# A change to a kernel

A Trainium2 kernel in raw Bass. Each change is traced through the code before it is run; then its result is given, and at the end why.

## The inputs

From the reference program:

~~~python
kernel_name = 'mk_seq_preln_d2_jaxref_r8_2044e9'
~~~

The reference program's inputs, by name, type and shape:

~~~text
L0_attn_hidden_states: float32 [8, 256, 128]
L0_attn_W_qkv: float32 [2048, 128]
L0_attn_conv_w: float32 [2048, 1, 4]
L0_attn_W_z: float32 [1024, 128]
L0_attn_W_b: float32 [16, 128]
L0_attn_W_a: float32 [16, 128]
L0_attn_dt_bias: float32 [16]
L0_attn_A_log: float32 [16]
L0_attn_norm_weight: float32 [64]
L0_attn_W_out: float32 [128, 1024]
L0_ffn_gate_w: float32 [8, 128]
L0_ffn_gate_b: float32 [8]
L0_ffn_w1: float32 [8, 128, 176]
L0_ffn_b1: float32 [8, 176]
L0_ffn_w3: float32 [8, 128, 176]
L0_ffn_b3: float32 [8, 176]
L0_ffn_w2: float32 [8, 176, 128]
L0_ffn_b2: float32 [8, 128]
L0_ffn_sw1: float32 [128, 176]
L0_ffn_sb1: float32 [176]
L0_ffn_sw3: float32 [128, 176]
L0_ffn_sb3: float32 [176]
L0_ffn_sw2: float32 [176, 128]
L0_ffn_sb2: float32 [128]
L1_attn_ln1_g: float32 [128]
L1_attn_ln1_b: float32 [128]
L1_attn_ln2_g: float32 [128]
L1_attn_ln2_b: float32 [128]
L1_attn_Wqkv: float32 [128, 384]
L1_attn_Wo: float32 [128, 128]
L1_attn_W1: float32 [128, 512]
L1_attn_b1: float32 [512]
L1_attn_W2: float32 [512, 128]
L1_attn_b2: float32 [128]
L1_ffn_shared_up: float32 [1, 128, 512]
L1_ffn_shared_down: float32 [1, 512, 128]
L1_ffn_routed_up: float32 [8, 128, 512]
L1_ffn_routed_down: float32 [8, 512, 128]
L1_ffn_router_w: float32 [128, 8]
~~~

## The kernel

This version passes the check below. Parts that the changes do not touch are left out, as marked.

~~~python
from contextlib import ExitStack
import numpy as np
import concourse.bass as bass
from concourse import mybir
F32 = mybir.dt.float32
BF16 = mybir.dt.bfloat16
ALU = mybir.AluOpType
ACT = mybir.ActivationFunctionType
X_AXIS = mybir.AxisListType.X
XY_AXIS = mybir.AxisListType.XY
P = 128
SEQS, SEQ = 8, 256
CH = SEQ // P
PAIRS, G = SEQS // 2, 2 * CH
KH, VH, DH = 8, 16, 64
QK_TILES, V_TILES = 4, 8
MIX = 2 * QK_TILES + V_TILES
NP = MIX // 2
TAPS = 4
BATCH = 4
NB = VH // BATCH
BLOCK = 32
QUADS = P // BLOCK
HEADS = CH * VH
# ... lines 25 to 32 left out
C_ID, C_UPTO, C_BEYOND = 0, 128, 256
# ... lines 34 to 81 left out
        self.engine, self.sem, self.seq, self.per_seq, self.n = engine, sem, seq, per_seq, 0
    def did(self, instruction):
        self.n += 1
        instruction.then_inc(self.sem, 1)
    def settle(self, but=0):
        if self.n > but:
            self.engine.wait_ge(self.sem, self.seq * self.per_seq + self.n - but)
def program(nc, t, out):
    with ExitStack() as ctx:
# ... lines 91 to 95 left out
        ident, upto, beyond = con[:, C_ID:C_ID + P], con[:, C_UPTO:C_UPTO + P], con[:, C_BEYOND:C_BEYOND + P]
# ... lines 97 to 126 left out
        arena = sb("arena", [P, ARENA])
        taken = {1: 0, 2: AT_REST}
        def carve(phase, shape, at=None):
            n = int(np.prod(shape))
            if at is None:
                at = taken[phase]
            taken[phase] = max(taken[phase], at + n)
            assert at + n <= ARENA
            names = "abcd"[:len(shape)]
            v = arena[:, at:at + n]
            if len(shape) == 1:
                return v
            return v.rearrange(f"p ({' '.join(names)}) -> p {' '.join(names)}", **dict(zip(names[1:], shape[1:])))
# ... lines 140 to 145 left out
        xs64 = carve(1, [HEADS, DH])
# ... lines 147 to 158 left out
        assert taken[1] == AT_REST
        w_z = carve(1, [VH * DH])
# ... lines 161 to 167 stand in the diff
        pre = sb("pre", [P, CH, 2 * VH])
        sp_s = sb("sp_s", [P, CH, 2 * VH])
# ... lines 170 to 175 left out
        dm = [carve(1, [HEADS, P]) for _ in range(2)]
        um = carve(1, [HEADS, P])
        k_tok = carve(1, [QK_TILES, P])
        v_tok = carve(1, [CH, VH, DH])
        eps = carve(1, [VH, DH])
        w_eps = carve(1, [VH, DH])
# ... lines 182 to 188 stand in the diff
        o_rstd = sb("o_rstd", [P, VH])
        hzT = w_eps[:, :, :].rearrange("p (m a) d -> p m (a d)", a=2)
# ... lines 191 to 226 left out
        ps = ctx.enter_context(nc.psum_tensor("ps", [P, 8, 512], F32))
        names = (
# ... lines 229 to 233 left out
            "conv_done qk_silu v_silu z_psum z_done gam_psum gam_ready "
            "ktok_psum ktok_ready vtok_psum vtok_ready gm_ready sum_psum dm_ready kk_psum at_ready pt_ready "
            "w1_in atc_ready t2_ready tt_ready uc_ready um_blocks a32_psum x32_ready b32_psum u32_ready a64_psum x64_ready "
            "b64_psum u64_ready e_psum e_ready we_ready s_psum s_ready o_psum hz_ready hz_sq o_var o_rstd_ready "
            "merged hn_ready ks_psum r_ready qs_psum qs_done hzT_psum hzT_ready y_psum "
# ... lines 239 to 247 left out
        def after(engine, name, count):
            if count > 0:
# ... lines 250 to 255 stand in the diff
            return ap.unsqueeze(2).to_broadcast([ap.shape[0], ap.shape[1], n])
        def over_last3(ap, n):
# ... lines 258 to 262 left out
        def conv_tile(f, m):
            return mix_qk[f % 2][:, m, :] if m < 2 * QK_TILES else mix_v[:, m - 2 * QK_TILES, :]
        def khead(k):
            return k % QK_TILES, DH * (k // QK_TILES)
        @block.sync
        def _(sp):
# ... lines 269 to 272 left out
            sp.dma_start(w_z, t["w_z"]).then_inc(s["w_a_in"], 16)
            sp.dma_start(w_out[:, :, :], t["w_out"]).then_inc(s["w_a_in"], 16)
            sp.dma_start(x_in[:, :, :], tokens(t["x"], 0)).then_inc(s["x_loaded"], 16)
            for it in range(-2, SEQS):
                has_i, has_n, has_f = stages(it)
                if has_f and it + 3 < SEQS:
                    sp.wait_ge(s["d_h_ready"], it + 3)
                    sp.dma_start(x_ln[:, :, :], tokens(t["x"], it + 3)).then_inc(s["ln_loaded"], 16)
                if has_i:
                    sp.wait_ge(s["x_updated"], CH * (it + 1))
                    sp.dma_start(tokens(out, it), x_res[:, :, :]).then_inc(s["x1_stored"], 16)
                    if it + 1 < SEQS:
                        sp.dma_start(x_in[:, :, :], tokens(t["x"], it + 1)).then_inc(s["x_loaded"], 16)
                if it + 2 == SEQS - 1:
                    sp.wait_ge(s["mix_psum"], NP * SEQS)
                    sp.dma_start(w1, t["w1"]).then_inc(s["w1_in"], 16)
                if it + 1 == SEQS - 1:
                    sp.wait_ge(s["b64_psum"], 4 * SEQS)
                    sp.wait_ge(s["um_blocks"], QUADS * SEQS)
# ... lines 292 to 299 left out
            sp.wait_ge(s["x1_stored"], 16 * SEQS)
# ... lines 301 to 310 left out
        def _(pool):
# ... lines 312 to 320 left out
            pool.dma_start(w2r[DH:DH + H1R, 1:E:2, :], t["w2r"][DH:DH + H1R, 0:E // 2, :]).then_inc(s["w_b_in"], 16)
# ... lines 322 to 333 left out
            pool.tensor_scalar(w_out[:, :, :], w_out[:, :, :], norm_w[:, 0:1], None, ALU.mult)\
# ... lines 335 to 340 left out
            def masked_decays(n, k):
                c, b = k // NB, k % NB
                if k == 0:
                    pool.wait_ge(s["logdec_ready"], n + 1)
                    after(pool, "uc_ready", n)
                if k == 2:
                    after(pool, "b32_psum", 2 * n)
                if k >= NB:
                    pool.wait_ge(s["sum_psum"], CH * NB * n + k - NB + 1)
                pool.tensor_tensor(gm[k % NB].rearrange("p (h n) -> p h n", h=BATCH), over_heads(upto, BATCH),
                                   over_last(log_decay[n % 2][:, c, BATCH * b:BATCH * (b + 1)], P), ALU.mult)\
                    .then_inc(s["gm_ready"], 1)
            def weighted(i, b):
                pool.wait_ge(s["e_ready"], 4 * i + b // 2 + 1)
                hs = slice(BATCH * b, BATCH * (b + 1))
                pool.tensor_tensor(w_eps[:, hs, :], eps[:, hs, :], over_last(ends[i % 2][:, 1, hs], DH), ALU.mult)\
                    .then_inc(s["we_ready"], 1)
            def root_of_squares(i, c):
                pool.wait_ge(s["o_var"], CH * i + c + 1)
                pool.tensor_tensor(o_rstd[:, :], ssq[:, :], half_power[:, 0:VH], ALU.pow).then_inc(s["o_rstd_ready"], 1)
            for it in range(-2, SEQS):
                has_i, has_n, has_f = stages(it)
# ... lines 363 to 370 stand in the diff
                        weighted(i, b)
                if has_n:
                    for k in range(5, CH * NB):
                        masked_decays(n, k)
                if has_i:
# ... lines 376 to 382 stand in the diff
                pool.wait_ge(s["ln_var"], i * N_LN + k + 1)
                pool.tensor_tensor(rstd[:, lo:hi], var_eps[:, lo:hi], half_power[:, lo:hi], ALU.pow)\
                    .then_inc(s["ln_rstd"], 1)
            def pair_layers(it, more):
# ... lines 387 to 390 left out
                me.did(pool.tensor_tensor(x2[:, :, :], x2[:, :, :], xp[:, :, :], ALU.add))
                me.settle()
                pool.tensor_tensor(x2[:, :, :], x2[:, :, :], over_heads(a_b2[:, :], G), ALU.add)\
# ... lines 394 to 396 left out
                pool.tensor_tensor(x2[:, :, :], x2[:, :, :], h_tok[:, :, :], ALU.add).then_inc(s["h_pool"], 1)
# ... lines 398 to 408 left out
        def _(act):
# ... lines 410 to 412 left out
            for j in range(2):
                act.dma_start(norm_w[DH * j:DH * (j + 1), :], t["norm_weight"].rearrange("(d a) -> d a", a=1))\
# ... lines 415 to 424 left out
            def turned_norm(f):
                act.wait_ge(s["d_hT_psum"], f + 1)
                after(act, "z_psum", 4 * (f - 2))
                act.activation(hT3[:, f % 3, :], ps[:, 3, 0:SEQ], ACT.Copy).then_inc(s["d_hT_ready"], 1)
            def exponentials(f):
                act.wait_ge(s["exp_in_ready"], f + 1)
                after(act, "logdec_ready", f)
                act.activation(exp_out[:, :, :], exp_in[:, :, :], ACT.Exp).then_inc(s["exp_done"], 1)
            def decay_matrix(n, k):
                c, b = k // NB, k % NB
                if b == 0:
                    after(act, "o_psum", 4 * (n - 2) + 2 * (c + 1))
                act.wait_ge(s["sum_psum"], CH * NB * n + k + 1)
                for h in range(BATCH):
                    v = BATCH * b + h
                    ins = act.activation(dm[n % 2][:, BATCH * k + h, :], ps[:, k % 2, h * P:(h + 1) * P], ACT.Exp,
                                         bias=log_beta[n % 2][:, c, v:v + 1])
                ins.then_inc(s["dm_ready"], 1)
            def chunk_ends(n):
                act.wait_ge(s["gam_psum"], n + 1)
                after(act, "qs_done", 2 * (n - 1))
                after(act, "we_ready", NB * (n - 1))
                act.activation(ends[n % 2][:, :, :], ps[:, 3, 0:2 * VH].rearrange("p (a h) -> p a h", a=2), ACT.Exp)\
                    .then_inc(s["gam_ready"], 1)
            def seed(f, p):
                act.wait_ge(s["mix_psum"], NP * f + p + 1)
                if p == 0:
                    after(act, "qs_psum", 2 * (f - 1))
                if p == QK_TILES:
                    after(act, "vtok_psum", 4 * f)
# ... lines 455 to 458 left out
            def silu(f, p):
                act.wait_ge(s["conv_done"], NP * f + p + 1)
                if p < QK_TILES:
                    both = mix_qk[f % 2][:, 2 * p:2 * p + 2, :]
                else:
                    both = mix_v[:, 2 * p - 2 * QK_TILES:2 * p - 2 * QK_TILES + 2, :]
                act.activation(both, both, ACT.Silu).then_inc(s["qk_silu" if p < QK_TILES else "v_silu"], 1)
            def v_tokens(n, c, j):
                act.wait_ge(s["vtok_psum"], 4 * n + 2 * c + j + 1)
                after(act, "e_psum", 4 * n)
                act.activation(v_tok[:, c, 8 * j:8 * (j + 1), :], ps[:, 3 + j, :].rearrange("p (a b) -> p a b", b=DH),
                               ACT.Copy).then_inc(s["vtok_ready"], 1)
            def k_tokens(n):
                act.wait_ge(s["ktok_psum"], n + 1)
                after(act, "s_psum", n)
                act.activation(k_tok[:, :, :], ps[:, 3, :].rearrange("p (a b) -> p a b", b=P), ACT.Copy)\
                    .then_inc(s["ktok_ready"], 1)
            def diagonal_blocks(n, c):
                hs = slice(VH * c, VH * (c + 1))
                act.wait_ge(s["at_ready"], CH * NB * n + NB * (c + 1))
                after(act, "b32_psum", 2 * n)
                after(act, "um_blocks", QUADS * n)
                for q in range(QUADS):
                    r = slice(BLOCK * q, BLOCK * (q + 1))
                    act.activation(atc[r, hs, :], at[r, hs, r], ACT.Copy).then_inc(s["atc_ready"], 1)
            def solved32(n, c):
                act.wait_ge(s["a32_psum"], 2 * n + c + 1)
                after(act, "b32_psum", 2 * n)
                act.wait_ge(s["sum_psum"], CH * NB * (n + 1))
# ... lines 488 to 493 left out
            def unit_blocks(n, q):
                act.wait_ge(s["uc_ready"], n + 1)
                after(act, "e_psum", 4 * n)
                r = slice(BLOCK * q, BLOCK * (q + 1))
                act.activation(um[r, :, r], uc[r, :, :], ACT.Copy, scale=-1.0).then_inc(s["um_blocks"], 1)
            def merged32(n, c):
                hs = slice(VH * c, VH * (c + 1))
                act.wait_ge(s["b32_psum"], 2 * n + c + 1)
                after(act, "e_psum", 4 * n)
                src = ps[:, LEVEL32[c], :].rearrange("p (h d) -> p h d", d=BLOCK)
                act.wait_ge(s["t2_ready"], n + 1)
                act.activation(tt[32:64, hs, 0:32], src[32:64], ACT.Copy)
                act.activation(um[64:96, hs, 96:128], src[64:96], ACT.Copy, scale=-1.0)
                act.activation(um[0:32, hs, 32:64], src[0:32], ACT.Copy, scale=-1.0).then_inc(s["u32_ready"], 1)
            def solved64(n, c, g):
# ... lines 509 to 514 stand in the diff
                hs = slice(VH * c + 8 * g, VH * c + 8 * (g + 1))
                act.wait_ge(s["b64_psum"], 4 * n + 2 * c + g + 1)
                act.activation(um[0:64, hs, 64:128], ps[0:64, MERGE64[2 * c + g], :].rearrange("p (h d) -> p h d", d=DH), ACT.Copy)\
                    .then_inc(s["u64_ready"], 1)
            def solutions(i, c):
                if c == 0:
                    after(act, "o_psum", 4 * i)
                else:
                    act.wait_ge(s["o_psum"], 4 * i + 2)
                    act.wait_ge(s["we_ready"], NB * (i + 1))
                for g in range(2):
                    act.wait_ge(s["e_psum"], 4 * i + 2 * c + g + 1)
                    act.activation(eps[:, 8 * g:8 * (g + 1), :], ps[:, 5 + g, :].rearrange("p (a b) -> p a b", b=DH), ACT.Copy)\
# ... lines 528 to 536 stand in the diff
                after(act, "qs_psum", 2 * i)
                act.activation(state[:, :, :], ps[:, 6, :].rearrange("p (a b) -> p a b", b=P), ACT.Copy)\
                    .then_inc(s["s_ready"], 1)
# ... lines 540 to 546 stand in the diff
                    act.wait_ge(s["r_ready"], 2 * (i + 1))
                else:
                    act.wait_ge(s["y_psum"], CH * i + 1)
                act.activation(hzT[:, 4 * j:4 * (j + 1), :], ps[:, (6 if c == 0 else 5 + j), :].rearrange("p (a b) -> p a b", b=P),
                               ACT.Copy).then_inc(s["hzT_ready"], 1)
# ... lines 552 to 579 stand in the diff
                if has_n:
                    diagonal_blocks(n, 1)
# ... lines 582 to 587 stand in the diff
                    k_tokens(n)
                if has_f:
                    for p in range(5):
                        seed(f, p)
                if has_i:
                    turned_heads(i, 0, 0)
# ... lines 594 to 599 stand in the diff
                    merged32(n, 0)
                    merged32(n, 1)
# ... lines 602 to 605 left out
                if has_f:
# ... lines 607 to 613 left out
                if has_f:
# ... lines 615 to 618 left out
                if has_f:
                    silu(f, 0)
                    silu(f, 1)
                    seed(f, 7)
                if has_n:
                    merged64(n, 1, 1)
# ... lines 625 to 645 stand in the diff
            def pair_layers(it, more):
                def transpose_out(k, gb=None):
# ... lines 648 to 663 left out
                for k, i in enumerate(UP_ORDER):
# ... lines 665 to 667 left out
                    if k % 2 == 1:
                        act.wait_ge(s["prod_ready"], it * UP0 + k + 1)
                        act.activation(hid0[:, i - 1:i + 1, :], prod[(k // 2) % 2], ACT.Silu)\
# ... lines 671 to 721 left out
        def _(pe):
# ... lines 723 to 727 left out
            for bank in LEVEL32:
                for h in range(BATCH):
                    pe.transpose(ps[:, bank, h * P:(h + 1) * P], ident, ident)
# ... lines 731 to 737 stand in the diff
            def beta_decay(f):
                pe.wait_ge(s["d_hT_ready"], f + 1)
                after(pe, "conv_done", NP * f)
                for c in range(CH):
                    mm = pe.matmul(ps[:, 4, 32 * c:32 * (c + 1)], hT3[:, f % 3, c * P:(c + 1) * P], w_ba[:, :],
                                   start=True, stop=True)
                mm.then_inc(s["ba_psum"], 1)
# ... lines 745 to 764 stand in the diff
                    pe.wait_ge(s["conv_done"], NP * f + p - 1)
                elif not has_n:
                    pe.wait_ge(s["exp_in_ready"], f + 1)
                elif p < 2:
                    pe.wait_ge(s["dm_ready"], CH * NB * n + p + 7)
                elif p == 2:
                    pe.wait_ge(s["pt_ready"], CH * NB * (n + 1))
                elif p == 3:
                    pe.wait_ge(s["vtok_ready"], 4 * (n + 1))
                else:
                    pe.wait_ge(s["ktok_ready"], n + 1)
                for j in range(2):
                    m = 2 * p + j
                    mm = pe.matmul(ps[:, PAIR_BANK[p], j * SEQ:(j + 1) * SEQ], w_mix[:, m * P:(m + 1) * P], hT3[:, f % 3, :],
                                   start=True, stop=True)
                mm.then_inc(s["mix_psum"], 1)
            def decay_sums(n, k):
                if k < 2:
                    pe.wait_ge(s["conv_done"], NP * n + k + 1)
                else:
                    pe.wait_ge(s["dm_ready"], CH * NB * n + k - 1)
                pe.matmul(ps[:, k % 2, :].rearrange("p (h n) -> p h n", h=BATCH), causal_bf[:, 0, :],
                          over_heads(ident_bf[:, :], BATCH), start=True, stop=False, skip_group_check=True)
                pe.wait_ge(s["gm_ready"], CH * NB * n + k + 1)
                pe.matmul(ps[:, k % 2, :], beyond, gm[k % NB], start=False, stop=True, skip_group_check=True)\
                    .then_inc(s["sum_psum"], 1)
            def key_products(n, k):
                c, b = k // NB, k % NB
                cs = slice(c * P, (c + 1) * P)
                if k == 0:
                    pe.wait_ge(s["qk_silu"], QK_TILES * (n + 1))
                    pe.wait_ge(s["conv_done"], NP * n + 3)
                else:
                    pe.wait_ge(s["pt_ready"], CH * NB * n + k)
                for g in range(2):
                    m, r = khead(2 * b + g)
                    mm = pe.matmul(ps[:, 2, 2 * P * g:2 * P * (g + 1)].rearrange("p (q n) -> p q n", q=2),
                                   mix_qk[n % 2][r:r + DH, QK_TILES + m, cs], mix_qk[n % 2][r:r + DH, m::QK_TILES, cs],
                                   start=True, stop=True)
                mm.then_inc(s["kk_psum"], 1)
            def v_tokens(n, f, c, j, has_f):
                if c == 0 and j == 0:
                    pe.wait_ge(s["v_silu"], (NP - QK_TILES) * (n + 1))
                    pe.wait_ge(s["gam_ready"], n + 1)
                elif c == 0:
                    if has_f:
# ... lines 811 to 813 left out
                for m in range(4):
                    mm = pe.transpose(ps[:, 3 + j, m * P:(m + 1) * P], mix_v[:, 4 * j + m, c * P:(c + 1) * P], ident)
                mm.then_inc(s["vtok_psum"], 1)
            def k_tokens(n):
                pe.wait_ge(s["vtok_ready"], 4 * n + 3)
                for m in range(QK_TILES):
                    mm = pe.transpose(ps[:, 3, m * P:(m + 1) * P], mix_qk[n % 2][:, QK_TILES + m, 0:P], ident)
                mm.then_inc(s["ktok_psum"], 1)
# ... lines 822 to 829 stand in the diff
                    pe.matmul(ps[32:64, LEVEL32[c], o], at[0:32, v, 32:64], tt[0:32, v, 0:32], start=True, stop=True)
                    mm = pe.matmul(ps[96:128, LEVEL32[c], o], at[64:96, v, 96:128], tt[64:96, v, 0:32], start=True, stop=True)
# ... lines 832 to 843 left out
            def solve64(i, n, c, g, has_i):
# ... lines 845 to 849 left out
                for h in range(8):
                    v = VH * c + 8 * g + h
                    mm = pe.matmul(ps[64:128, LEVEL64[2 * c + g], DH * h:DH * (h + 1)], at[0:64, v, 64:128], tt[0:64, v, :],
                                   start=True, stop=True)
                mm.then_inc(s["a64_psum"], 1)
            def merge64(n, c, g):
# ... lines 856 to 860 left out
                for h in range(8):
                    v = VH * c + 8 * g + h
                    mm = pe.matmul(ps[0:64, MERGE64[2 * c + g], DH * h:DH * (h + 1)], xs64[64:128, v, :], um[64:128, v, 64:128],
                                   start=True, stop=True)
                mm.then_inc(s["b64_psum"], 1)
            def solve(i, c):
                for g in range(2):
                    if c == 0 and g == 0:
                        pe.wait_ge(s["u64_ready"], 4 * (i + 1))
                        pe.wait_ge(s["vtok_ready"], 4 * (i + 1))
                        after(pe, "hzT_ready", 4 * i - 1)
                    if c == 0 and g == 1:
                        after(pe, "hzT_ready", 4 * i)
# ... lines 874 to 877 left out
                    for h in range(8):
                        v = 8 * g + h
                        mm = pe.matmul(ps[:, 5 + g, h * DH:(h + 1) * DH], um[:, VH * c + v, :], v_tok[:, c, v, :],
                                       start=True, stop=True)
                    mm.then_inc(s["e_psum"], 1)
            def outputs(i, c):
                for g in range(2):
                    pe.wait_ge(s["e_ready"], 4 * i + 2 * c + g + 1)
                    if c == 0 and g == 0:
                        after(pe, "x_updated", CH * i)
                    if c == 1 and g == 0:
                        pe.wait_ge(s["qs_done"], 2 * i + 2)
                    for h in range(8):
                        v = 8 * g + h
                        mm = pe.matmul(ps[:, (7, 5)[g], h * DH:(h + 1) * DH], dm[i % 2][:, VH * c + v, :], eps[:, v, :],
                                       start=True, stop=True)
                    mm.then_inc(s["o_psum"], 1)
            def end_state(i):
                pe.wait_ge(s["ktok_ready"], i + 1)
                for k in range(KH):
                    m, r = khead(k)
                    if k % 2 == 0:
                        pe.wait_ge(s["we_ready"], NB * i + k // 2 + 1)
                    mm = pe.matmul(ps[r:r + DH, 6, m * P:(m + 1) * P], k_tok[:, m, r:r + DH],
                                   w_eps[:, 2 * k:2 * k + 2, :].rearrange("p a b -> p (a b)"), start=True, stop=True)
                mm.then_inc(s["s_psum"], 1)
            def from_state(i, first, banks, frees, done):
                for g in range(2):
                    pe.wait_ge(s[frees[g][0]], frees[g][1])
                    for m in range(QK_TILES):
                        r = DH * g
                        mm = pe.matmul(ps[:, banks[g], m * P:(m + 1) * P], mix_qk[i % 2][r:r + DH, first + m, P:2 * P],
                                       state[r:r + DH, m, :], start=True, stop=True)
                    mm.then_inc(s[done], 1)
            def turn_heads(i, n, c, j, has_n):
# ... lines 913 to 916 left out
                elif c == 0:
                    pe.wait_ge(s["hzT_ready"], 4 * i + 1)
                elif has_n:
                    pe.wait_ge(s["u64_ready"], 4 * n + 2 + j)
                elif j == 0:
                    pe.wait_ge(s["hz_ready"], 4 * (i + 1))
                else:
                    pe.wait_ge(s["x_updated"], CH * i + 1)
# ... lines 925 to 931 stand in the diff
                if c == 1 and has_n:
                    pe.wait_ge(s["u64_ready"], 4 * (n + 1))
                if c == 1:
                    pe.wait_ge(s["hz_ready"], 4 * i + 3)
# ... lines 936 to 938 left out
            for it in range(-2, SEQS):
                has_i, has_n, has_f = stages(it)
                i, n, f = it, it + 1, it + 2
# ... lines 942 to 953 stand in the diff
                if has_n:
                    chunk_ends(n, f, has_f)
# ... lines 956 to 978 stand in the diff
                    solve(i, 1)
                    outputs(i, 1)
                if has_n:
                    for c in range(CH):
                        for j in range(2):
                            v_tokens(n, f, c, j, has_f)
                    k_tokens(n)
                if has_f:
                    for p in range(5):
                        project(f, p, n, has_n)
                if has_i:
                    turn_heads(i, n, 0, 0, has_n)
# ... lines 991 to 996 stand in the diff
                    merge32(n, 1)
                    solve64(i, n, 0, 0, has_i)
                    solve64(i, n, 0, 1, has_i)
                if has_f:
# ... lines 1001 to 1005 left out
                if has_f:
# ... lines 1007 to 1010 left out
                if has_f:
# ... lines 1012 to 1014 left out
                if has_f:
# ... lines 1016 to 1033 stand in the diff
                    mm = pe.transpose(ps[:, 7, c * P:(c + 1) * P], h_tok[:, c, :], ident)
                mm.then_inc(s["hT_psum"], 1)
            def pair_layers(it, more):
                def turn_tokens(k, src, ln):
                    pe.wait_ge(s["h_ready"], it * N_LN + ln + 1)
                    for c in range(G):
                        mm = pe.transpose(ps[:, 7, c * P:(c + 1) * P], src[:, c, :], ident)
# ... lines 1041 to 1059 left out
                for c in range(G):
                    mm = pe.transpose(ps[0:E + 1, 6, c * P:(c + 1) * P], rw[:, c, :], ident)
# ... lines 1062 to 1087 left out
                def turn_qk(c):
# ... lines 1089 to 1091 left out
                    for q in range(2):
                        for g in range(AG):
                            mm = pe.transpose(ps[:, 4 + 2 * (c % 2) + q, g * P:(g + 1) * P],
                                              qk_tok[:, c, q, AG * g:AG * (g + 1), :].rearrange("p h d -> p (h d)"),
                                              ident)
# ... lines 1097 to 1237 left out
        def _(dve):
            dve.wait_ge(s["consts_in"], 16)
            dve.tensor_copy(ident_bf[:, :], ident).then_inc(s["setup_dve"], 1)
# ... lines 1241 to 1249 left out
            def norm_before(me, src, chunks, prefix):
# ... lines 1251 to 1258 left out
                dve.tensor_scalar(var_eps[:, lo:hi], mv[:, lo:hi, 1], 1e-5, None, ALU.add).then_inc(s[prefix + "ln_var"], 1)
# ... lines 1260 to 1274 left out
            def convolve(me, f, p):
# ... lines 1276 to 1286 left out
                ins.then_inc(s["conv_done"], 1)
            def exponents(me, i):
# ... lines 1289 to 1292 left out
                me.did(dve.tensor_tensor(pre[:, :, VH:2 * VH], ba[:, :, VH:2 * VH], over_heads(dt_bias[:, :], CH), ALU.add))
                me.settle()
                dve.scalar_tensor_tensor(exp_in[:, :, :], pre[:, :, :], -1.0, pre[:, :, :], ALU.mult, ALU.min)\
                    .then_inc(s["exp_in_ready"], 1)
            def log_decays(me, i, part):
                u = exp_out[:, :, :]
                ld = log_decay[i % 2][:, :, :]
                if part == 0:
                    dve.wait_ge(s["exp_done"], i + 1)
                    me.did(dve.tensor_scalar(sp_s[:, :, :], u, 2.0, None, ALU.add))
# ... lines 1303 to 1305 left out
                if part == 1:
                    me.did(dve.tensor_tensor(sp_s[:, :, :], sp_s[:, :, :], u, ALU.mult))
                    me.settle()
                    me.did(dve.tensor_tensor(sp_z[:, :, :], sp_s[:, :, :], sp_s[:, :, :], ALU.mult))
                    me.settle()
                    me.did(dve.tensor_scalar(sp_p[:, :, :], sp_z[:, :, :], ATANH[0], None, ALU.mult))
                    for a in ATANH[1:]:
                        me.settle()
                        me.did(dve.scalar_tensor_tensor(sp_p[:, :, :], sp_p[:, :, :], a, sp_z[:, :, :], ALU.add, ALU.mult))
                if part == 2:
                    me.settle()
                    me.did(dve.scalar_tensor_tensor(sp_p[:, :, :], sp_p[:, :, :], 1.0, sp_s[:, :, :], ALU.add, ALU.mult))
                    me.did(dve.tensor_scalar(pre[:, :, :], pre[:, :, :], 0.0, None, ALU.max))
                    me.settle()
                    me.did(dve.scalar_tensor_tensor(sp_p[:, :, :], sp_p[:, :, :], 2.0, pre[:, :, :], ALU.mult, ALU.add))
                    me.settle()
                    after(dve, "gm_ready", CH * NB * (i - 1))
                    after(dve, "gam_psum", i - 1)
                    after(dve, "dm_ready", CH * NB * (i - 1))
                    me.did(dve.tensor_scalar(log_beta[i % 2][:, :, :], sp_p[:, :, 0:VH], -1.0, None, ALU.mult))
                    me.did(dve.tensor_tensor(ld, sp_p[:, :, VH:2 * VH], over_heads(exp_a[:, 0, :], CH), ALU.mult))
                    me.settle()
                    me.did(dve.tensor_scalar(ld, ld, 1e4, -1.0, ALU.min, ALU.mult))
                    me.settle()
                    me.did(dve.tensor_tensor(ld, ld, over_heads(exp_a[:, 1, :], CH), ALU.mult))
                    me.settle()
                    dve.tensor_scalar(ld, ld, -200.0, None, ALU.max).then_inc(s["logdec_ready"], 1)
            def products(me, n, k):
                heads = slice(BATCH * k, BATCH * (k + 1))
                dve.wait_ge(s["kk_psum"], CH * NB * n + k + 1)
                dve.wait_ge(s["dm_ready"], CH * NB * n + k + 1)
                if k == 0:
                    after(dve, "a64_psum", 4 * n)
                qk = ps[:, 2, :].rearrange("p (k q n) -> p k q n", k=2, q=2)
                d = dm[n % 2][:, heads, :].rearrange("p (k v) n -> p k v n", k=2)
                dve.tensor_tensor(at[:, heads, :].rearrange("p (k v) n -> p k v n", k=2),
                                  qk[:, :, 1:2, :].to_broadcast([P, 2, 2, P]), d, ALU.mult).then_inc(s["at_ready"], 1)
                dve.tensor_tensor(d, qk[:, :, 0:1, :].to_broadcast([P, 2, 2, P]), d, ALU.mult).then_inc(s["pt_ready"], 1)
            def steps_of_inverse(me, n, first, last):
# ... lines 1345 to 1348 left out
                for j in range(max(first, 1), last):
# ... lines 1350 to 1352 left out
                    me.did(dve.tensor_tensor(tmp, inv[:, j + 1:BLOCK, j:j + 1].to_broadcast([P, rows, j]),
                                             inv[:, j:j + 1, 0:j].to_broadcast([P, rows, j]), ALU.mult))
# ... lines 1355 to 1363 left out
            def g16(i, hs):
                return over_last(ends[i % 2][:, 0, hs], DH)
            def halves(bank):
                return ps[:, bank, :].rearrange("p (h d) -> p h d", d=DH)
            def gated(me, i, c, g):
                hs = slice(8 * g, 8 * (g + 1))
                if g == 0:
                    dve.wait_ge(s["z_done"], 4 * i + 2 * (c + 1))
                dve.wait_ge(s["o_psum"], 4 * i + 2 * c + g + 1)
                o = halves((7, 5)[g])
                if c == 1:
# ... lines 1375 to 1390 stand in the diff
                    after(dve, "x1_stored", 16 * i)
                    dve.wait_ge(s["x_loaded"], 16 * i + 16)
                dve.wait_ge(s["y_psum"], CH * i + c + 1)
                dve.tensor_tensor(x_res[:, c, :], ps[:, 6 + c, 0:P], x_in[:, c, :], ALU.add)\
                    .then_inc(s["x_updated"], 1)
            def take_state(me, i):
                for g in range(2):
                    hs = slice(8 * g, 8 * (g + 1))
# ... lines 1399 to 1401 left out
                    me.did(dve.tensor_tensor(kstate[:, hs, :], halves((7, 5)[g]), g16(i, hs), ALU.mult))
                    me.settle()
                    dve.tensor_tensor(v_tok[:, 1, hs, :], v_tok[:, 1, hs, :], kstate[:, hs, :], ALU.subtract)\
                        .then_inc(s["r_ready"], 1)
            def query_state(me, i):
                for g in range(2):
                    hs = slice(8 * g, 8 * (g + 1))
                    dve.wait_ge(s["qs_psum"], 2 * i + g + 1)
                    dve.tensor_tensor(qstate[:, hs, :], halves((6, 7)[g]), g16(i, hs), ALU.mult)\
                        .then_inc(s["qs_done"], 1)
            me = Steps(dve, s["first_step"], 0, 0)
            for it in range(-2, SEQS):
                has_i, has_n, has_f = stages(it)
                i, n, f = it, it + 1, it + 2
                lanes = Steps(dve, s["inv_step"], n, INV_STEPS)
                if has_f:
# ... lines 1418 to 1420 left out
                if has_f:
# ... lines 1422 to 1433 left out
                if has_f:
# ... lines 1435 to 1446 left out
                if has_f:
# ... lines 1448 to 1469 left out
                if has_f:
# ... lines 1471 to 1484 left out
            def pair_layers(it, more):
# ... lines 1486 to 1489 left out
                def route(k, with_bias):
# ... lines 1491 to 1528 left out
                    dve.tensor_tensor(rw[:, :, 0:E], score[:, :, :], is2[:, :, :], ALU.mult).then_inc(s["rw_ready"], 1)
                dve.wait_ge(s["w_b_in"], 16 * 10)
                route(0, True)
                for k, i in enumerate(UP_ORDER):
# ... lines 1533 to 1535 left out
                    dve.scalar_tensor_tensor(prod[(k // 2) % 2][:, k % 2, :], ps[:, 2 * (k % 3), :], b1[:, i:i + 1],
                                             gate3[k % 4], ALU.add, ALU.mult).then_inc(s["prod_ready"], 1)
# ... lines 1538 to 1577 left out
                for u in range(UNITS):
# ... lines 1579 to 1583 left out
                    dve.tensor_reduce(heads, sc, X_AXIS, ALU.max, negate=True).then_inc(s["max_ready"], 1)
# ... lines 1585 to 1701 left out
~~~

## The check

Each version is built for the chip and then run in the instruction-level simulator with its race detector on. The run must end, and the outputs must be finite and agree with the reference within bounds. A version can fail by a data race, a semaphore race, a deadlock, NaN or inf, wrong values, a read of memory that it has not written, or a refusal by the build. The simulator fills memory that was never written with NaN and refuses most reads of bytes that still belong to an earlier tile.

## Change 1, to the kernel above

~~~diff
--- before.py
+++ after.py
@@ -161,7 +161,7 @@
         w_out = carve(1, [V_TILES, P])
         mix_qk = [carve(1, [2 * QK_TILES, SEQ]) for _ in range(2)]
         mix_v = carve(1, [V_TILES, SEQ])
-        hz = carve(1, [CH, VH, DH])
+        hz = carve(1, [3, VH, DH])
         hT3 = carve(1, [3, SEQ])
         exp_in = sb("exp_in", [P, CH, 2 * VH])
         exp_out = sb("exp_out", [P, CH, 2 * VH])
@@ -182,7 +182,7 @@
         state = carve(1, [QK_TILES, P])
         kstate = w_eps
         qstate = carve(1, [VH, DH])
-        hsq = carve(1, [VH, DH])
+        hsq = xs64[:, 0:VH, :]
         gm = [inv[:, 16 * r:16 * (r + 1), :].rearrange("p i j -> p (i j)") for r in range(2)]
         gm += [xs32[:, 16 * r:16 * (r + 1), :].rearrange("p b d -> p (b d)") for r in range(2)]
         ssq = sb("ssq", [P, VH])
@@ -250,6 +250,8 @@
                 engine.wait_ge(s[name], count)
         def stages(it):
             return 0 <= it < SEQS, 0 <= it + 1 < SEQS, 0 <= it + 2 < SEQS
+        def hz_slot(i, c):
+            return hz[:, (CH * i + c) % 3, :, :]
         def over_heads(ap, n):
             return ap.unsqueeze(1).to_broadcast([ap.shape[0], n, ap.shape[1]])
         def over_last(ap, n):
@@ -363,8 +365,6 @@
                 i, n, f = it, it + 1, it + 2
                 if has_f:
                     inverse_root_of_norm(f)
-                if has_n:
-                    masked_decays(n, 4)
                 if has_i:
                     after(pool, "y_psum", CH * i)
                     for b in range(NB):
@@ -376,7 +376,7 @@
                     root_of_squares(i, 0)
                     root_of_squares(i, 1)
                 if has_f:
-                    for k in range(NB):
+                    for k in range(NB + 1):
                         masked_decays(f, k)
             def inverse_root(i, k):
                 lo, hi = NORMS[k]
@@ -509,6 +509,7 @@
                 hs = slice(VH * c + 8 * g, VH * c + 8 * (g + 1))
                 act.wait_ge(s["a64_psum"], 4 * n + 2 * c + g + 1)
                 after(act, "b64_psum", 4 * n)
+                after(act, "o_var", CH * n)
                 act.activation(xs64[64:128, hs, :], ps[64:128, LEVEL64[2 * c + g], :].rearrange("p (h d) -> p h d", d=DH), ACT.Copy)\
                     .then_inc(s["x64_ready"], 1)
             def merged64(n, c, g):
@@ -528,9 +529,9 @@
                         .then_inc(s["e_ready"], 1)
             def gate(i, c, j):
                 act.wait_ge(s["z_psum"], 4 * i + 2 * c + j + 1)
-                after(act, "hzT_psum", 4 * (i - 1) + 2 * c + 2)
-                act.activation(hz[:, c, 8 * j:8 * (j + 1), :],
-                               ps[:, 3, :].rearrange("p (a b) -> p a b", b=DH), ACT.Silu)\
+                after(act, "hzT_psum", 4 * (i - 1) + 2 * c)
+                act.activation(hz_slot(i, c)[:, 8 * j:8 * (j + 1), :],
+                               ps[:, (7, 5)[j], :].rearrange("p (a b) -> p a b", b=DH), ACT.Silu)\
                     .then_inc(s["z_done"], 1)
             def end_state(i):
                 act.wait_ge(s["s_psum"], i + 1)
@@ -540,7 +541,8 @@
             def squares(i, c):
                 act.wait_ge(s["hz_ready"], 4 * i + 2 * (c + 1))
                 after(act, "o_var", CH * i + c)
-                act.activation(hsq[:, :, :], hz[:, c, :, :], ACT.Square).then_inc(s["hz_sq"], 1)
+                act.wait_ge(s["b64_psum"], 4 * (i + 1))
+                act.activation(hsq, hz_slot(i, c), ACT.Square).then_inc(s["hz_sq"], 1)
             def turned_heads(i, c, j):
                 act.wait_ge(s["hzT_psum"], 4 * i + 2 * c + j + 1)
                 if c == 0:
@@ -552,28 +554,23 @@
             for it in range(-2, SEQS):
                 has_i, has_n, has_f = stages(it)
                 i, n, f = it, it + 1, it + 2
-                if has_n:
-                    decay_matrix(n, 0)
-                    decay_matrix(n, 1)
                 if has_i:
                     solutions(i, 0)
                 if has_n:
-                    decay_matrix(n, 2)
+                    decay_matrix(n, 4)
                 if has_f:
                     turned_norm(f)
                 if has_n:
-                    decay_matrix(n, 3)
                     chunk_ends(n)
-                    decay_matrix(n, 4)
+                    decay_matrix(n, 5)
                 if has_i:
                     end_state(i)
                 if has_n:
-                    decay_matrix(n, 5)
                     diagonal_blocks(n, 0)
+                    decay_matrix(n, 6)
                 if has_f:
                     exponentials(f)
                 if has_n:
-                    decay_matrix(n, 6)
                     decay_matrix(n, 7)
                 if has_i:
                     squares(i, 0)
@@ -582,6 +579,8 @@
                 if has_i:
                     solutions(i, 1)
                 if has_n:
+                    for p in range(QK_TILES, NP):
+                        silu(n, p)
                     for c in range(CH):
                         for j in range(2):
                             v_tokens(n, c, j)
@@ -594,6 +593,9 @@
                     turned_heads(i, 0, 1)
                     squares(i, 1)
                 if has_n:
+                    for c in range(CH):
+                        for j in range(2):
+                            gate(n, c, j)
                     solved32(n, 0)
                     solved32(n, 1)
                     second_block(n)
@@ -625,21 +627,14 @@
                 if has_f:
                     silu(f, 2)
                     silu(f, 3)
-                if has_n:
-                    gate(n, 0, 0)
-                    gate(n, 0, 1)
+                    decay_matrix(f, 0)
+                    decay_matrix(f, 1)
                 if has_i:
                     turned_heads(i, 1, 0)
                     turned_heads(i, 1, 1)
                 if has_f:
-                    silu(f, 4)
-                    silu(f, 5)
-                if has_n:
-                    gate(n, 1, 0)
-                    gate(n, 1, 1)
-                if has_f:
-                    for p in range(QK_TILES + 2, NP):
-                        silu(f, p)
+                    decay_matrix(f, 2)
+                    decay_matrix(f, 3)
             def turned_first(i):
                 act.wait_ge(s["hT_psum"], i * N_HT + 1)
                 act.activation(hT0, ps[:, 7, :], ACT.Copy).then_inc(s["hT_ready"], 1)
@@ -731,7 +726,6 @@
             def turn_norm(f):
                 pe.wait_ge(s["d_h_ready"], f + 1)
                 after(pe, "conv_done", NP * f - 1)
-                after(pe, "z_done", 4 * (f - 1))
                 for c in range(CH):
                     mm = pe.transpose(ps[:, 3, c * P:(c + 1) * P], h_tok[:, c, :], ident)
                 mm.then_inc(s["d_hT_psum"], 1)
@@ -745,20 +739,18 @@
             def chunk_ends(n, f, has_f):
                 if has_f:
                     pe.wait_ge(s["d_hT_ready"], f + 1)
-                after(pe, "z_done", 4 * n)
                 pe.wait_ge(s["logdec_ready"], n + 1)
                 after(pe, "conv_done", NP * (n + 1))
                 pe.matmul(ps[:, 3, 0:VH], upto, log_decay[n % 2][:, 1, :], start=True, stop=True)
                 pe.matmul(ps[:, 3, VH:2 * VH], beyond, log_decay[n % 2][:, 0, :], start=True, stop=False)
                 pe.matmul(ps[:, 3, VH:2 * VH], ident, log_beta[n % 2][:, 0, :], start=False, stop=True)\
                     .then_inc(s["gam_psum"], 1)
-            def gate(n, c, j):
-                if c == 0 and j == 0:
-                    after(pe, "conv_done", min(NP * (n + 2) - 1, NP * SEQS))
-                    pe.wait_ge(s["ktok_ready"], n + 1)
-                else:
-                    pe.wait_ge(s["z_done"], 4 * n + 2 * c + j)
-                pe.matmul(ps[:, 3, :], hT3[:, n % 3, c * P:(c + 1) * P], w_z[:, 512 * j:512 * (j + 1)],
+            def gate(i, n, c, j, has_i):
+                if c == 1:
+                    pe.wait_ge(s["z_done"], 4 * n + j + 1)
+                elif has_i:
+                    pe.wait_ge(s["hz_ready"], 4 * i + 3 + j)
+                pe.matmul(ps[:, (7, 5)[j], :], hT3[:, n % 3, c * P:(c + 1) * P], w_z[:, 512 * j:512 * (j + 1)],
                           start=True, stop=True).then_inc(s["z_psum"], 1)
             def project(f, p, n, has_n):
                 if p >= 5:
@@ -822,8 +814,7 @@
             def solve32(i, n, c, has_i):
                 if c == 0:
                     pe.wait_ge(s["tt_ready"], n + 1)
-                if has_i:
-                    pe.wait_ge(s["hz_ready"], 4 * i + 3 + c)
+                pe.wait_ge(s["z_done"], 4 * n + 3 + c)
                 for h in range(VH):
                     v = VH * c + h
                     o = slice(BLOCK * h, BLOCK * (h + 1))
@@ -925,7 +916,7 @@
                 for m in range(4):
                     at_m = 8 * j + 2 * m
                     mm = pe.transpose(ps[:, (6 if c == 0 else 5 + j), m * P:(m + 1) * P],
-                                      hz[:, c, at_m:at_m + 2, :].rearrange("p a b -> p (a b)"), ident)
+                                      hz_slot(i, c)[:, at_m:at_m + 2, :].rearrange("p a b -> p (a b)"), ident)
                 mm.then_inc(s["hzT_psum"], 1)
             def project_out(i, n, c, has_n):
                 pe.wait_ge(s["hzT_ready"], 4 * i + 2 * (c + 1))
@@ -942,12 +933,12 @@
                 if has_i:
                     solve(i, 0)
                 if has_n:
-                    decay_sums(n, 2)
+                    decay_sums(n, 4)
                     key_products(n, 1)
                 if has_f:
                     turn_norm(f)
                 if has_n:
-                    decay_sums(n, 3)
+                    decay_sums(n, 5)
                     key_products(n, 2)
                 if has_i:
                     outputs(i, 0)
@@ -956,23 +947,21 @@
                 if has_f:
                     beta_decay(f)
                 if has_n:
-                    decay_sums(n, 4)
+                    decay_sums(n, 6)
                     key_products(n, 3)
                 if has_i:
                     end_state(i)
                 if has_n:
-                    decay_sums(n, 5)
+                    decay_sums(n, 7)
                     key_products(n, 4)
                 if has_i:
                     pe.wait_ge(s["s_ready"], i + 1)
                     from_state(i, QK_TILES, (7, 5), (("hz_ready", 4 * i + 1), ("hz_ready", 4 * i + 2)), "ks_psum")
                 if has_n:
-                    decay_sums(n, 6)
                     key_products(n, 5)
                 if has_i:
                     from_state(i, 0, (6, 7), (("s_ready", i + 1), ("r_ready", 2 * i + 1)), "qs_psum")
                 if has_n:
-                    decay_sums(n, 7)
                     key_products(n, 6)
                     key_products(n, 7)
                 if has_i:
@@ -991,6 +980,9 @@
                     turn_heads(i, n, 0, 1, has_n)
                     project_out(i, n, 0, has_n)
                 if has_n:
+                    for c in range(CH):
+                        for j in range(2):
+                            gate(i, n, c, j, has_i)
                     solve32(i, n, 0, has_i)
                     solve32(i, n, 1, has_i)
                     merge32(n, 0)
@@ -1016,18 +1008,15 @@
                     decay_sums(f, 0)
                     decay_sums(f, 1)
                     key_products(f, 0)
-                if has_n:
-                    gate(n, 0, 0)
                 if has_i:
                     turn_heads(i, n, 1, 0, has_n)
                     turn_heads(i, n, 1, 1, has_n)
-                if has_n:
-                    gate(n, 0, 1)
+                if has_f:
+                    decay_sums(f, 2)
                 if has_i:
                     project_out(i, n, 1, has_n)
-                if has_n:
-                    gate(n, 1, 0)
-                    gate(n, 1, 1)
+                if has_f:
+                    decay_sums(f, 3)
             def turn_first(i):
                 pe.wait_ge(s["h_ready"], i * N_LN + 1)
                 for c in range(G):
@@ -1375,16 +1364,16 @@
                     me.did(dve.tensor_tensor(qstate[:, hs, :], o, qstate[:, hs, :], ALU.add))
                     me.settle()
                     o = qstate[:, hs, :]
-                dve.scalar_tensor_tensor(hz[:, c, hs, :], o, DH ** -0.5, hz[:, c, hs, :], ALU.mult, ALU.mult)\
+                dve.scalar_tensor_tensor(hz_slot(i, c)[:, hs, :], o, DH ** -0.5, hz_slot(i, c)[:, hs, :], ALU.mult, ALU.mult)\
                     .then_inc(s["hz_ready"], 1)
             def sum_squares(me, i, c):
                 dve.wait_ge(s["hz_sq"], CH * i + c + 1)
-                me.did(dve.tensor_reduce(ssq[:, :], hsq[:, :, :], X_AXIS, ALU.add))
+                me.did(dve.tensor_reduce(ssq[:, :], hsq, X_AXIS, ALU.add))
                 me.settle()
                 dve.tensor_scalar(ssq[:, :], ssq[:, :], 1.0 / DH, 1e-6, ALU.mult, ALU.add).then_inc(s["o_var"], 1)
             def normalise(i, c):
                 dve.wait_ge(s["o_rstd_ready"], CH * i + c + 1)
-                dve.tensor_tensor(hz[:, c, :, :], hz[:, c, :, :], over_last(o_rstd[:, :], DH), ALU.mult)\
+                dve.tensor_tensor(hz_slot(i, c), hz_slot(i, c), over_last(o_rstd[:, :], DH), ALU.mult)\
                     .then_inc(s["hn_ready"], 1)
             def residual(i, c):
                 if c == 0:
~~~

### Trace

1. Hunks in order.
 - `hz` grows from CH to 3 slots of [VH, DH]. `hT3` and the later phase-1 carves shift.
 - `hsq` stops being a carve and becomes `xs64[:, 0:VH, :]`.
 - `hz_slot(i, c)` is (2i+c) % 3.
 - Pool: `masked_decays(·, 4)` moves from the start of the next trip to the end of this one.
 - Act `solved64` gains a wait on `o_var`.
 - Act `gate`: `hzT_psum` count lowered by 2, PSUM bank 3 becomes 7/5.
 - Act `squares` gains a `b64_psum` wait and writes the alias.
 - Act order: `decay_matrix` 0–3 go to the previous trip, `silu` 4–7 to the next, `gate(n)` before `solved32`.
 - PE: `turn_norm` and `chunk_ends` drop `z_done`; `gate` gets new banks and waits; `solve32` waits on `z_done`; `turn_heads` reads the slot; `decay_sums` 2, 3 move back a trip.
 - DVE: slot names in `gated` and `normalise`; `sum_squares` reads the alias.

2. Space. `hz` adds 16*64 = 1024 elements and the removed `hsq` gives back 1024. Both come after `assert taken[1] == AT_REST`, so the total and the assert are unchanged.

3. Ring of three. Gate (n,0) takes index 2n, whose earlier occupant is 2n-3 = (n-2, 1). Its last transpose makes `hzT_psum` 4(n-2)+4 = 4(n-1), which is the new wait with c = 0. Gate (n,1) replaces index 2n-2 = (n-1, 0), finished at 4(n-1)+2, again the new wait. For n=0,1 the slots are 0,1,2,0; (1,1) waits for 2. `after(act, "hzT_psum", 4 * (i - 1) + 2 * c)` closes this, and PE reaches those transposes (`turn_heads(i, n, 0, j)`) before `gate`, so there is no cycle.

4. Banks 7 and 5. The earlier occupant is `outputs(i, 1)`, read by DVE `gated`, which increments `hz_ready` to 4i+3+g. PE `gate` with c=0 waits `4 * i + 3 + j`, matching bank by bank. With c=1 it waits `z_done` 4n+j+1, exactly the ACT read of that bank for c=0. `solve32` then waits 4n+3+c. The old wait `hz_ready 4i+3+c` tied `LEVEL32[0]` to 7 and `LEVEL32[1]` to 5, and c=1 gates finish at those same counts. At it=-1 no `outputs` exists and earlier writes there are PE's own. No bank is open to two engines here.

5. Bank 3 without `z_done`. Gates no longer use bank 3. `turn_norm` still waits `conv_done`, `chunk_ends` still waits `d_hT_ready` and `conv_done`, and `v_tokens` waits `gam_ready`. The removed waits had no other printed duty. `hT3[f % 3]` is still held by `z_psum` 4(f-2).

6. Decay order, trip it=0 (i=0, n=1, f=2). At the end PE runs `decay_sums(2, 0)`, `(2, 1)`, later `(2, 2)` with `dm_ready` ≥ 17. Act has `decay_matrix(2, 0)` before `turned_heads(0, 1, 0)`, needing `sum_psum` 17 and `o_psum` 2, both already obtainable. It writes `dm[0]` heads 0–15, read by `outputs(0, 0)`, whose count is 2. Next trip: `decay_sums(2, 4)` waits `dm_ready` 19, supplied by the earlier trip. `(2, 6)` waits 21, supplied by `decay_matrix(2, 4)` behind `solutions(1, 0)`, whose `e_psum` PE issued first. `(2, 7)` waits 22; act reaches `decay_matrix(2, 5)` after `chunk_ends`, whose matmul PE issues before. `diagonal_blocks(n, 0)` needs `at_ready` 8n+4, from `key_products(n, 3)` earlier on PE. No cycle shows.

7. Pool. `masked_decays(f, 4)` reuses `gm[0]` after `sum_psum` 8f+1, which PE's `decay_sums(f, 0)` gives in the same trip. `masked_decays(n, 5)` is behind `weighted(i, ·)`, whose `e_ready` comes from `solve(i, 0)`, ahead of `decay_sums(n, 5)`. Open orders on DVE are in left-out lines.

8. `silu(n, 4..7)` late: it waits `conv_done` 8n+p+1, and `v_tokens` on PE waits `v_silu` 4(n+1). The next writer of `mix_v` is held by `seed(f, 4)`, later on the same act queue and after `vtok_psum` 4f. The delay is harmless.

9. `hsq` inside `xs64`, ordinary trips. `squares(i, c)` writes partitions 0–127, heads 0–15. The previous reader is `merge64(i, ·)`, counted by `b64_psum` 4(i+1), newly awaited. The next writer is `solved64(i+1, 0, ·)`, which waits `o_var` 2(i+1), the end of `sum_squares(i, 1)`. Act places `squares(i, 1)` before `solved64(n, ·)`, so that wait can be met. Between sequences the alias is ordered.

10. `hsq` inside `xs64`, the last trips. Does anything else take these bytes? `xs64 = carve(1, [HEADS, DH])` stands before `assert taken[1] == AT_REST`, in the low part of the arena, whereas the old `hsq` stood after it. On the sync queue:
 `if it + 1 == SEQS - 1:` `sp.wait_ge(s["b64_psum"], 4 * SEQS)` and `sp.wait_ge(s["um_blocks"], QUADS * SEQS)`, followed by left-out lines 292 to 299.
 These waits are the last reads of the inverse buffers: `um_blocks` the last read of `uc`, `b64_psum` the last read of `xs64` by `merge64` (the `at` and `tt` reads end already with `a64_psum`). The block beside it waits for the last `mix_psum` and then loads `w1`, so the pattern is an early load of later weights over dead phase-1 buffers. The exact target is unseen, but a wait as late as `b64_psum` points at `xs64`; its other operand `um` is still read by `solve(7, ·)`, so it cannot be the target.

11. Follow the values at it=6, n=7. `b64_psum` reaches 32 when the final `merge64(7, 1, 1)` completes, which meets sync's wait on it; sync starts its load once `x_updated` 14 and `um_blocks` 32 hold too. At it=7, act runs `squares(7, 0)`: it waits `hz_ready` 30, `o_var` 14, `b64_psum` 32. The last is the same condition that sync's guard waits for. Act then writes all of `hsq`; DVE reduces from it; `squares(7, 1)` writes again. No printed wait on act or DVE names the load's completion, and sync's guard does not name `hz_sq` or `o_var` 16. Before the change `xs64` was dead at `b64_psum` 32; now its last use is `o_var` 16. The diff leaves sync's waits alone.

12. The Trainium skill's DMA page says a DMA's data is known to have landed only once its completion semaphore has the full increment, so nothing orders the load against these writes. If the race went unnoticed, the squares of the last sequence would overwrite weights, or weights would enter `ssq`, giving wrong values. The detector meets the unordered pair first.

13. Weighing. The ring, the banks, the reordered decays and the `silu` move close on printed waits. The alias closes for i=0..6 but not at i=7, where the early weight load and `squares(7, ·)` share the wait for `b64_psum` 32 and have no order between them. The remaining doubt is the unseen target of lines 292 to 299. The forecast is a data race on the former `xs64` bytes in the last trip.

Verdict before the run: it fails with a data race (chance of passing: 22 in 100).

### Result

The version failed with a data race.

~~~text
RaceCondition: Single-core race (core 0)
WRITE(arena) without proper synchronization with prior op WRITE(arena) that updates w_c_in to 96, but this WRITE only waited on w_c_in >= 0. The prior op is SDMA packets on HWDGE queue of SP (qSPDynamicHW) engines 0,1,2,3,4,5,6,7,8,9,10,11,12,13,14,15 (#29 on engine 0).
Prior Instruction I-98 :  SP DMACopy wait:S[um_blocks]>=32 out=[dt.float32@arena_set+9216:[[44032, 128], [1, 384]]] in=[dt.float32@in_a_wqkv_set:[[384, 128], [1, 384]]] queue=qSPDynamicHW mode=Copy oob_is_err=True cce_op=AluOpType.bypass single_packet=False ant_dge_precooked=True  update:S[w_c_in]+=16
Current Instruction I-2241 : ACT Activation wait:S[b64_psum]>=32 out=[dt.float32@arena_set+9472:[[44032, 128], [1, 1024]]] in=[dt.float32@arena_set+23808:[[44032, 128], [1, 1024]], 0, 1, 0] func=ActivationFunctionType.Square  update:S[hz_sq]++1
~~~

## Trying a fix

Steps 10 and 11 found it: prior I-98 loads 9216 to 9600 after `um_blocks` 32; current I-2241 squares into 9472 to 10496 after `b64_psum` 32, with `w_c_in` 96 unawaited. The load must wait for the alias's last read, `o_var` 16; holding `squares` instead would reverse it.

~~~diff
--- before.py
+++ after.py
@@ -291,4 +291,5 @@
                 if it + 1 == SEQS - 1:
                     sp.wait_ge(s["b64_psum"], 4 * SEQS)
+                    sp.wait_ge(s["o_var"], CH * SEQS)
                     sp.wait_ge(s["um_blocks"], QUADS * SEQS)
                     sp.dma_start(a_wqkv, t["a_wqkv"]).then_inc(s["w_c_in"], 16)
~~~

`o_var` 16 follows both `squares(7, ·)` and their settled reductions, so every late load on sync comes after them. No cycle shows: sync has already issued the store for sequence 6 and the `x_in` load for sequence 7, and nothing printed before `o_var` 16 needs `w_c_in`. The remaining risk is a second fault in the final layers, where the carves shifted by 1024 elements may meet later tiles or loads in left-out lines. A pass is more likely than not. Chance of passing: 73 in 100.

The patched version passed the check.

The run confirms that `o_var` 16 orders the load after the last squares and their reduction; not run on a chip. It cures the race and keeps the whole change, giving up the overlap of the loads behind that wait with trip 7 up to `o_var` 16. The forecast's "every late load on sync" is too wide: the `w1` load starts a trip earlier. Most of the lines behind the new wait are left out, so that no other load meets the alias unordered rests on the pass. The sync wait for `b64_psum` is now implied, as `squares` awaits it.

## Why change 1 failed

The deciding rule is in the code and the message: two writes to one address, one by a DMA that one engine issues and one by another engine, need a wait between them, direct or through other waits, and two waits for the same count give none. Before the change `hsq` was a carve of its own, so `xs64` really was dead at `b64_psum` 32 and sync's guard was enough. The Trainium skill's DMA page says data has landed only at the full completion increment, so a chip could also mix weights and squares; not run there.

The trace in hindsight. The forecast was right, by the real cause. Steps 10 and 11 decided it, and `hz_ready` 30, `o_var` 14 and `b64_psum` 32 for `squares(7, 0)` all recount. One detail of step 6 is off: `decay_matrix(2, 0)` alone writes `dm[0]` heads 0 to 3, and heads 0 to 15 take `decay_matrix(2, 0)` to `decay_matrix(2, 3)`; its closing stands. Step 10 inferred the load's target from the printed waits, since lines 292 to 299 are left out; the message settles it as `wqkv`, partly under the squares. Step 4's closing, "No bank is open to two engines here", rests partly on the unprinted `LEVEL32` and `PAIR_BANK`, and step 7 leaves DVE orders unseen. The patched version keeps the alias, the three-slot ring, the new gate banks and the moved decays, so the run supports those closings in the simulator, step 9's on the ordinary trips included.

To carry over. When a scratch buffer is moved onto memory thought dead, check every later reuse of those bytes, in the last trips too, including early DMA loads released by the old last reader, not only the buffer's own next writer.
